# A change to a kernel

A Trainium2 kernel in raw Bass. Each change is traced through the code before it is run; then its result is given, and at the end why.

## The inputs

From the reference program:

~~~python
kernel_name = 'mk_seq_preln_d1_jaxref_r8_e5b9c1'
~~~

The reference program's inputs, by name, type and shape:

~~~text
L0_attn_query: float32 [2, 1024, 128]
L0_attn_W_qkv: float32 [384, 128]
L0_attn_b_qkv: float32 [384]
L0_attn_W_out: float32 [128, 128]
L0_attn_b_out: float32 [128]
L0_attn_quantum_weights: float32 [4, 8, 8]
L0_attn_photonic_phases: float32 [16, 128]
L0_attn_entanglement_gates: float32 [3, 8, 4]
L0_attn_superposition_logits: float32 [4]
L0_ffn_gate_w: float32 [64, 128]
L0_ffn_gate_bias: float32 [64]
L0_ffn_Wg: float32 [64, 88, 128]
L0_ffn_Wu: float32 [64, 88, 128]
L0_ffn_Wd: float32 [64, 128, 88]
L0_ffn_Sg: float32 [176, 128]
L0_ffn_Su: float32 [176, 128]
L0_ffn_Sd: float32 [128, 176]
~~~

## The kernel

This version passes the check below. Parts that the changes do not touch are left out, as marked.

~~~python
from contextlib import ExitStack
import numpy as np
import concourse.bass as bass
from concourse import mybir
F32 = mybir.dt.float32
F32R = mybir.dt.float32r
U32 = mybir.dt.uint32
I32 = mybir.dt.int32
ALU = mybir.AluOpType
ACT = mybir.ActivationFunctionType
AX = mybir.AxisListType
P = 128
T, E = 2048, 128
HEADS, D, CIRC, DEPTH = 8, 16, 4, 3
CHUNK = 512
NCHUNK = T // CHUNK
S = CHUNK // P
TILES = T // P
N4 = 4
NP = P // N4
NQ = 16
NE, NI, NG, TOPG, TOPK = 64, 88, 8, 4, 8
SCALING = D ** -0.5
LN_EPS = 1e-5
PI = float(np.pi)
TWO_PI_A = 6.28125
TWO_PI_B = float((np.array([2 * np.pi - TWO_PI_A], np.float32).view(np.uint32) & np.uint32(0xFFFFF000))
                 .view(np.float32)[0])
TWO_PI_C = float(2 * np.pi - TWO_PI_A - TWO_PI_B)
ROUND = 1.5 * 2.0 ** 23
PI_SAFE = 3.1415925
TAKEN = -3.0e38
HALVES = 2
HT = TILES // HALVES
SLOTS = P * P
GROUP = 4
GROUPS = P // GROUP
G_ROWS = GROUP * P
ROWS = NE * NI
MT = ROWS // P
D_EARLY, D_STEP, UP_STEP = 24, 8, 4
UP_COL = NE * E
FRONT_COL = D_EARLY * E
W_COLS = UP_COL + 2 * ROWS
W_PARTS = 1 + (NE - D_EARLY) // D_STEP + 2 * (MT // UP_STEP)
CEIL_SHIFT = 63.5 / P
BLANKS = SLOTS * E // (P * TILES * NE)
BLANKED = (((0, 6), (6, 10), (0, 0)), ((10, 16), (16, 21), (0, 0)), ((21, 27), (27, 32), (0, 0)), ((0, 0),) * DEPTH)
A_HALF, A_PREV, A_PHASE, A_PHASE2, A_CIRC = 0, 3, 6, 7, 8
NANG = 12
class Chain:
    def __init__(self, eng, sem):
        self.eng, self.sem, self.base, self.k = eng, sem, 0, 0
    def start(self, base):
        self.base, self.k = base, 0
    def step(self, ins):
        ins.then_inc(self.sem, 1)
        self.k += 1
        return self.k
    def after(self, k):
        self.eng.wait_ge(self.sem, self.base + k)
    def link(self, ins):
        self.after(self.step(ins))
# ... lines 64 to 72 stand in the diff
def build(nc, x_d, wqkv_d, bqkv_d, wout_d, bout_d, qw_d, phase_d, gates_d, logit_d,
          gw_d, gbias_d, wpack_d, out_d):
    x_rows = x_d.rearrange("b s e -> (b s) e")
    out_rows = out_d.rearrange("b s e -> (b s) e")
    def dram(name, shape):
        return nc.dram_tensor(name, shape, F32, kind="Internal").ap()
    v_d = dram("v_rows", [T, E])
    k_d = dram("k_strips", [NCHUNK, S, HEADS, D, 2, P])
    q_d = dram("q_strips", [NCHUNK, S, 2, HEADS, D, 2, P])
    y_d = dram("y_rows", [NCHUNK, NQ, HEADS, D, P // S])
    slots_d = [dram(f"slot_rows{h}", [SLOTS, E]) for h in range(HALVES)]
    with ExitStack() as whole:
        def sem(name):
            return whole.enter_context(nc.semaphore(name))
        def keep(name, shape, dt=F32):
            return whole.enter_context(nc.sbuf_tensor(name, shape, dt))
        x = keep("x", [P, TILES, E])
        ident = keep("ident", [P, P])
        wall = keep("wall", [P, W_COLS])
        xn2 = keep("xn2", [P, TILES, E])
        rw = keep("rw", [P, TILES, NE])
        pos = keep("pos", [P, TILES, NE])
        pos8 = keep("pos8", [P, TILES, 8])
        rows8 = keep("rows8", [P, TILES * 8], U32)
        tile_col = keep("tile_col", [1, 2, HALVES * P], I32)
        groups_due = keep("groups_due", [1, NCHUNK, 8], U32)
        w_loaded, slots_filled = sem("w_loaded"), [sem(f"slots_filled{h}") for h in range(HALVES)]
        bank = [whole.enter_context(nc.psum_tensor(f"bank{n}", [P, 512], F32)) for n in range(8)]
        attention(nc, x_rows, wqkv_d, bqkv_d, wout_d, bout_d, qw_d, phase_d, gates_d, logit_d,
                  gw_d, gbias_d, v_d, k_d, q_d, y_d, wpack_d, slots_d, out_rows, wall, w_loaded, x, xn2, rw,
                  pos, pos8, rows8, tile_col, groups_due, slots_filled, ident, bank)
def attention(nc, x_rows, wqkv_d, bqkv_d, wout_d, bout_d, qw_d, phase_d, gates_d, logit_d,
              gw_d, gbias_d, v_d, k_d, q_d, y_d, wpack_d, slots_d, out_rows, wall, w_loaded, x, xn2, rw,
              pos, pos8, rows8, tile_col, groups_due, slots_filled, ident, bank):
    with ExitStack() as ctx:
        def sb(name, shape, dt=F32):
            return ctx.enter_context(nc.sbuf_tensor(name, shape, dt))
        def sem(name):
            return ctx.enter_context(nc.semaphore(name))
        front_at = [FRONT_COL]
        def front(*shape):
            n = int(np.prod(shape))
            a = front_at[0]
            front_at[0] = a + n
            assert front_at[0] <= W_COLS
            flat = wall[:, a:a + n]
            if len(shape) == 1:
                return flat
            names = "abc"[:len(shape)]
            return flat.rearrange(f"p ({' '.join(names)}) -> p {' '.join(names)}",
                                  **{k: m for k, m in zip(names, shape)})
        wqkv = front(3 * E)
        bqkv = front(3 * E)
        gwt = sb("gwt", [E, NE])
        gbias = sb("gbias", [P, NE])
        wout = sb("wout", [P, E])
        wout_in = front(E)
        bout = sb("bout", [P, E])
        qw = sb("qw", [P, CIRC])
        logit = sb("logit", [P, CIRC])
        phase = sb("phase", [P, 1])
        gates = sb("gates", [P, DEPTH, 2, 2])
        own_head = sb("own_head", [P, 1])
        shift = front(P)
        stay = front(P)
        maps = front(DEPTH, 3, P)
        ang = sb("ang", [P, 2, NANG])
        turns = sb("turns", [P, 2, NANG])
        sc = sb("sc", [P, 2, NANG])
        gain = sb("gain", [P, DEPTH, 2])
        first = sb("first", [P, 2, 2])
        ratio = sb("ratio", [P, CIRC])
        coef = sb("coef", [P, CIRC])
        coef_t = sb("coef_t", [P, CIRC])
        sup = sb("sup", [P, CIRC])
        sup_s = sb("sup_s", [P, 4])
        eps = sb("eps", [P, 2])
        tick = sb("tick", [P, 16])
        pair_sum = sb("pair_sum", [P, 48])
        pair_back = sb("pair_back", [P, 8, P])
        before = sb("before", [P, NG, NG])
# ... lines 154 to 275 left out
             "tile_e_ready", "tile_row_ps", "tile_row_ready", "last8_ready", "last1_ready", "last_ps", "due_ready"))
        sh_w = sb("sh_w", [P, 2, 3, P])
        sh_act = [sb(f"sh_act{n}", [P, CHUNK]) for n in range(2)]
        sh_hid_home = sb("sh_hid", [P, 2 * CHUNK])
        sh_hid = [sh_hid_home[:, n * CHUNK:(n + 1) * CHUNK] for n in range(2)]
        sh_loaded, sh_gate_ps, sh_up_ps, sh_silu, sh_hid_ready, sh_down_ps, sh_added = (
            sem(n) for n in ("sh_loaded", "sh_gate_ps", "sh_up_ps", "sh_silu", "sh_hid_ready", "sh_down_ps",
                             "sh_added"))
        RING, X_RING, BACK, BATCH = 4, 8, 32, 4
        LAST = HALVES * GROUPS
        EARLY, IN_TAIL = 8, 6
        slot_x = kbd_home[:, :].rearrange("p (r t e) -> p r t e", r=X_RING, t=GROUP)
        slot_xT = amp_home[:, 0:2 * G_ROWS].rearrange("p (r n) -> p r n", r=2)
        hidT = amp_home[:, 2 * G_ROWS:4 * G_ROWS].rearrange("p (r n) -> p r n", r=2)
        gate = ex_home[:, 0:2 * GROUP * NI].rearrange("p (r t c) -> p r t c", r=2, t=GROUP)
        hid = sh_hid_home[:, 0:2 * GROUP * NI].rearrange("p (r t c) -> p r t c", r=2, t=GROUP)
        slot_y = qs_home[:, :].rearrange("p (r t e) -> p r t e", r=RING, t=GROUP)
        back = vbd_home[:, :].rearrange("p (r e) -> p r e", r=BACK)
        wk = sb("wk", [P, TILES, 8])
        match = mix[:, :].rearrange("p (k e) -> p k e", k=8)
        slot_x_in = [sem(f"slot_x_in{n}") for n in range(X_RING)]
        y_out = [sem(f"slot_y_out{n}") for n in range(RING)]
        back_in = [sem(f"back_in{n}") for n in range(BACK // BATCH)]
        slot_xT_ps, slot_xT_ready, up_ps, gate_ready, hid_ready, hidT_ps, hidT_ready, down_ps, slot_y_ready = (
            sem(n) for n in ("slot_xT_ps", "slot_xT_ready", "up_ps", "gate_ready", "hid_ready", "hidT_ps",
                             "hidT_ready", "down_ps", "slot_y_ready"))
        wk_ready, added, groups_stored, stored = (sem(n) for n in ("wk_ready", "added", "groups_stored", "stored"))
        PAIRS = S * 8
        ADD_FROM = (GROUPS - 6, GROUPS + 2, 2 * GROUPS - 6, LAST + 2)
        ADD_LAG = GROUPS - 2
        SHARED = (3, 0, 1, 2)
        LAST_FREE = NCHUNK * PAIRS - PAIRS + 2
        def backward(m):
            q, k, i = m // PAIRS, 7 - m % PAIRS // S, m % S
            return q, q * S + i, k
        def xT_bank(s):
            return 0 if s < EARLY else s % 2
        def up_bank(s):
            return 2 if s < EARLY else 2 + 2 * (s % 2)
        def tiles_sync(sp):
            def rows_of(d, s):
                g = s % GROUPS
                return d[s // GROUPS][g * G_ROWS:(g + 1) * G_ROWS, :].rearrange("(p t) e -> p t e", t=GROUP)
            def load(s):
                if s % GROUPS == 0:
                    sp.wait_ge(slots_filled[s // GROUPS], 16 * HT * 8)
                if s >= X_RING:
                    sp.wait_ge(slot_xT_ps, s - X_RING + 1)
                sp.dma_start(slot_x[:, s % X_RING, :, :], rows_of(slots_d, s)).then_inc(slot_x_in[s % X_RING], 16)
            def store(s):
                sp.wait_ge(slot_y_ready, s + 1)
                sp.dma_start(rows_of(slots_d, s), slot_y[:, s % RING, :, :]).then_inc(y_out[s % RING], 16)
            def landed(s):
                sp.wait_ge(y_out[s % RING], 16 * (s // RING + 1))
                sp.sem_inc(groups_stored, 1)
            sp.wait_ge(pat_ps, NCHUNK)
            for s in range(X_RING):
                load(s)
            for s in range(LAST):
                if s + X_RING < LAST:
                    load(s + X_RING)
                store(s)
                if s >= RING - 1:
                    landed(s - RING + 1)
            for s in range(LAST - RING + 1, LAST):
                landed(s)
            for n in range(TILES):
                sp.wait_ge(added, (n // S + 1) * PAIRS - S + n % S + 1)
                if n % S == 0:
                    sp.wait_ge(sh_added, SHARED.index(n // S) + 1)
                sp.dma_start(out_rows[n * P:(n + 1) * P, :], x[:, n, :]).then_inc(stored, 16)
            sp.wait_ge(stored, 16 * TILES)
        def tiles_gpsimd(pool):
            pool.wait_ge(due_ready, 1)
            pool.wait_ge(r_ps, 2 * NCHUNK)
            for m in range(NCHUNK * PAIRS):
                q, n, k = backward(m)
                if m % PAIRS == 0:
                    _, awaited = nc.values_load_multi_w_load_instructions(
                        groups_due[0:1, q, :], engines=(mybir.EngineType.Pool,), min_val=1, max_val=LAST)
# ... lines 356 to 361 stand in the diff
                nc.gpsimd.indirect_dma_start(out=back[:, m % BACK, :], out_offset=None, in_=slots_d[q // 2][:, :],
                                             in_offset=at_k).then_inc(back_in[m % BACK // BATCH], 16)
        def tiles_scalar(act):
            a_ = nc.scalar
            def transposed(s):
                act.wait_ge(slot_xT_ps, s + 1)
                if s >= 2:
                    act.wait_ge(up_ps, 2 * (s - 1))
                a_.activation(slot_xT[:, s % 2, :], bank[xT_bank(s)][:, :], ACT.Copy).then_inc(slot_xT_ready, 1)
            def silu(s):
                for b in range(2):
                    act.wait_ge(up_ps, 2 * s + b + 1)
                    if s >= 2:
                        act.wait_ge(hid_ready, 2 * (s - 2) + b + 1)
                    src = bank[up_bank(s) + b][:, 0:4 * NI].rearrange("p (t c) -> p t c", t=2)
                    a_.activation(gate[:, s % 2, 2 * b:2 * b + 2, :], src[:, :, 0:NI], ACT.Silu).then_inc(gate_ready, 1)
            def hidden_transposed(s):
                act.wait_ge(hidT_ps, s + 1)
                if s >= 2:
                    act.wait_ge(down_ps, s - 1)
                a_.activation(hidT[0:NI, s % 2, :], bank[6][0:NI, :], ACT.Copy).then_inc(hidT_ready, 1)
            def rows_out(s):
                act.wait_ge(down_ps, s + 1)
                if s >= RING:
                    act.wait_ge(y_out[s % RING], 16 * (s // RING))
                a_.activation(slot_y[:, s % RING, :, :].rearrange("p t e -> p (t e)"), bank[7][:, :], ACT.Copy)\
                    .then_inc(slot_y_ready, 1)
            def first():
                transposed(0)
            def second():
                transposed(1)
            def others():
                silu(0)
                for s in range(1, LAST + 1):
                    if s + 1 < LAST:
                        transposed(s + 1)
                    if s < LAST:
                        silu(s)
                    hidden_transposed(s - 1)
                    if 2 <= s < EARLY + 2:
                        rows_out(s - 2)
                shared()
            def shared():
                for n in range(2 * NCHUNK):
                    act.wait_ge(sh_gate_ps, n + 1)
                    if n >= 2:
                        act.wait_ge(sh_hid_ready, n - 1)
                    a_.activation(sh_act[n % 2][0:NI, :], bank[2 * (n % 2)][0:NI, :], ACT.Silu).then_inc(sh_silu, 1)
            return first, second, others
        def tiles_vector(dve):
            v = nc.vector
            def hidden(s):
                for b in range(2):
                    dve.wait_ge(gate_ready, 2 * s + b + 1)
                    if s >= 2:
                        dve.wait_ge(hidT_ps, s - 1)
                    src = bank[up_bank(s) + b][:, 0:4 * NI].rearrange("p (t c) -> p t c", t=2)
                    v.tensor_tensor(hid[:, s % 2, 2 * b:2 * b + 2, :], gate[:, s % 2, 2 * b:2 * b + 2, :],
                                    src[:, :, NI:2 * NI], ALU.mult).then_inc(hid_ready, 1)
            def rows_out(s):
                dve.wait_ge(down_ps, s + 1)
                if s >= RING:
                    dve.wait_ge(y_out[s % RING], 16 * (s // RING))
                v.tensor_copy(slot_y[:, s % RING, :, :].rearrange("p t e -> p (t e)"), bank[7][:, :])\
                    .then_inc(slot_y_ready, 1)
            def weights_of(u):
                n = u // 4
                if n and u % 4 == 0:
                    dve.wait_ge(wk_ready, 8 * n)
                for k in range(2 * (u % 4), 2 * (u % 4) + 2):
                    v.scalar_tensor_tensor(out=match[:, k, :], in0=pos[:, n, :], scalar=pos8[:, n, k:k + 1],
                                           in1=rw[:, n, :], op0=ALU.is_equal, op1=ALU.mult,
                                           accum_out=wk[:, n, k:k + 1]).then_inc(wk_ready, 1)
            def add_back(m):
                _, n, k = backward(m)
                if m == 0:
                    dve.wait_ge(wk_ready, 8 * TILES)
                if m >= S:
                    dve.wait_ge(added, m - S + 1)
                if m == LAST_FREE:
                    dve.wait_ge(sh_added, 1)
                if m % BATCH == 0:
                    dve.wait_ge(back_in[m % BACK // BATCH], 16 * BATCH * (m // BACK + 1))
                v.scalar_tensor_tensor(out=x[:, n, :], in0=back[:, m % BACK, :], scalar=wk[:, n, k:k + 1],
# ... lines 446 to 704 left out
                down_weights(a, a + D_STEP)
            for n, (step, count) in enumerate(((dm_ready, NCHUNK), (rz_ready, NCHUNK), (pr_ready, NCHUNK * 4),
                                               (lg_ready, NCHUNK - 1), (amp_ready, NCHUNK * 4 - 2),
                                               (amp_ready, NCHUNK * 4))):
                sp.wait_ge(step, count)
                up_weights(n)
            measured(NCHUNK - 1)
            up_weights(6)
            up_weights(7)
            for n, (step, count) in enumerate(((sel_ready, NCHUNK - 1), (place_ready, NCHUNK - 1), (x1_ready, NCHUNK))):
                sp.wait_ge(step, count)
                up_weights(8 + n)
            tiles_sync(sp)
        @block.gpsimd
        def _(pool):
            c = Chain(pool, pool_s)
            g = nc.gpsimd
            g.memset(tick[:, :], 0.0).then_inc(tick_set, 1)
            c.link(g.memset(ident[:, :], 0.0))
            c.link(g.affine_select(out=ident[:, :], in_=ident[:, :], compare_op=ALU.not_equal, fill=1.0,
                                   base=0, pattern=[[-1, P]], channel_multiplier=1))
            g.memset(tick[:, 2:3], 0.0).then_inc(ident_set, 1)
            c.link(g.memset(own_head[:, :], 1.0))
            c.link(g.affine_select(out=own_head[:, :], in_=own_head[:, :], compare_op=ALU.is_gt, fill=0.0,
                                   base=(HEADS - 1) * D, pattern=[[0, 1]], channel_multiplier=-1))
            g.memset(tick[:, 3:4], 0.0).then_inc(heads_set, 1)
            c.link(g.memset(shift[:, :], 0.0))
            c.link(g.affine_select(out=shift[:, :], in_=shift[:, :], compare_op=ALU.not_equal, fill=1.0,
                                   base=-D, pattern=[[-1, P]], channel_multiplier=1))
            c.link(g.affine_select(out=stay[:, :], in_=ident[:, :], compare_op=ALU.is_ge, fill=0.0,
                                   base=-(HEADS - 1) * D, pattern=[[0, P]], channel_multiplier=1))
            c.step(g.memset(pair_sum[:, 0:16], 0.0))
            c.step(g.memset(pair_sum[:, 32:48], 0.0))
            c.link(g.memset(pair_sum[:, 16:32], 1.0))
            pv = pair_sum[:, 16:32]
            c.link(g.affine_select(out=pv, in_=pv, compare_op=ALU.is_ge, fill=0.0, base=0,
                                   pattern=[[-8, 16]], channel_multiplier=1))
            c.link(g.affine_select(out=pv, in_=pv, compare_op=ALU.is_gt, fill=0.0, base=8,
                                   pattern=[[8, 16]], channel_multiplier=-1))
            c.link(g.memset(pair_back[:, :, :], 1.0))
            c.link(g.affine_select(out=pair_back[:, :, :], in_=pair_back[:, :, :], compare_op=ALU.is_ge, fill=0.0,
                                   base=0, pattern=[[P, 8], [1, P]], channel_multiplier=-8))
            c.link(g.affine_select(out=pair_back[:, :, :], in_=pair_back[:, :, :], compare_op=ALU.is_gt, fill=0.0,
                                   base=8, pattern=[[-P, 8], [-1, P]], channel_multiplier=8))
            c.link(g.memset(circ[:, :, :], 0.0))
            cv = circ[:, :, :].rearrange("p c (q i) -> p c q i", q=4)
            for q in range(CIRC):
                c.link(g.affine_select(out=cv[:, q], in_=cv[:, q], compare_op=ALU.not_equal, fill=1.0,
                                       base=-8 * q, pattern=[[-32, 4], [-1, 8]], channel_multiplier=1))
            c.link(g.memset(before[:, :, :], 1.0))
            c.link(g.affine_select(out=before[:, :, :], in_=before[:, :, :], compare_op=ALU.is_gt, fill=0.0,
                                   base=0, pattern=[[1, NG], [-1, NG]], channel_multiplier=0))
            c.link(g.memset(eps[:, 0:1], LN_EPS))
            c.link(g.memset(eps[:, 1:2], 1e-12))
            g.memset(score[:, :, :], 0.0)
            g.memset(choice[:, :, :, :], 0.0).then_inc(consts, 1)
            for s in range(S):
                for h in range(0, HEADS, HEADS // 2):
                    ins = g.memset(kbd[:, s, h:h + HEADS // 2, :], 0.0)
            ins.then_inc(zeroed, 1)
            for n in range(0, TILES, TILES // 2):
                k = c.step(g.memset(pos[:, n:n + TILES // 2, :], 0.0))
            c.after(k)
            def blank_slots(n):
                h, a = n // BLANKS, n % BLANKS
                blank = slots_d[h].rearrange("(a p r) e -> a p (r e)", a=BLANKS, p=P)
                g.dma_start(blank[a], pos[:, :, :].rearrange("p n e -> p (n e)")).then_inc(slots_blank[h], 16)
            c.link(g.memset(ones[:, :], 1.0))
            c.link(g.memset(upper[:, :], 1.0))
            c.link(g.affine_select(out=upper[:, :], in_=upper[:, :], compare_op=ALU.is_gt, fill=0.0,
                                   base=0, pattern=[[1, P]], channel_multiplier=-1))
            g.iota(tile_i[:, :], pattern=[[0, 1]], base=0, channel_multiplier=1).then_inc(upper_set, 1)
            g.tensor_tensor(maps[:, 0, 0, :], shift[:, :], stay[:, :], ALU.add).then_inc(map0_ready, 1)
            def blanks(f, k):
                if BLANKED[f][k][0] < BLANKED[f][k][1]:
                    for w in "qk":
                        pool.wait_ge(ctrl_ready[w], f * DEPTH + k + 1)
                for n in range(*BLANKED[f][k]):
                    blank_slots(n)
            def slots_out(m):
# ... lines 785 to 791 stand in the diff
                pool.wait_ge(xn_ready, f * S + S)
                g.tensor_tensor(tick[:, 12 + f:13 + f], tick[:, 2:3], tick[:, 2:3], ALU.add)
                xi = x[:, bass.ds(f * S, S), :]
                g.tensor_tensor(xi, xi, bout[:, :].unsqueeze(1).to_broadcast([P, S, E]), ALU.add).then_inc(biased, 1)
            def stages(f=None, b=None, w=None):
                if f is not None:
                    for k in range(DEPTH):
                        blanks(f, k)
                    bias(f)
            stages(f=0)
            stages(f=1, b=0)
            for j in range(NCHUNK - 2):
                stages(f=j + 2, b=j + 1, w=j)
            for m in range(NCHUNK):
                slots_out(m)
            tiles_gpsimd(pool)
        @block.vector
        def _(dve):
            v = nc.vector
            c = Chain(dve, dve_s)
            def carry():
                v.tensor_copy(tick[:, 1:2], tick[:, 0:1])
            def moments(n, st, mv, rt, var):
                carry()
                for s in range(S):
                    k = c.step(v.bn_stats(st[:, s, :], x[:, bass.ds(n * S + s, 1), :].rearrange("p a e -> p (a e)")))
                c.after(k)
                carry()
                for s in range(S):
                    k = c.step(v.bn_aggr(mv[:, s, :], st[:, s, :]))
                c.after(k)
                v.tensor_scalar(rt[:, :], mv[:, :, 1], LN_EPS, None, ALU.add).then_inc(var, 1)
            def normalise(n, mv, rt, std, rstd, std_ready, dst, ready):
                dve.wait_ge(std_ready, n + 1)
                c.link(v.reciprocal(rstd[:, :], std[:, :]))
                c.link(v.tensor_tensor(rt[:, :], rt[:, :], rstd[:, :], ALU.mult))
                c.link(v.tensor_tensor(rt[:, :], rt[:, :], rstd[:, :], ALU.mult))
                c.link(v.tensor_scalar(rt[:, :], rt[:, :], -0.5, 1.5, ALU.mult, ALU.add))
                c.link(v.tensor_tensor(rstd[:, :], rstd[:, :], rt[:, :], ALU.mult))
                for s in range(S):
                    to = dst[:, n * S + s, :] if dst is xn2 else dst[:, s, :]
                    v.tensor_scalar(to, x[:, bass.ds(n * S + s, 1), :].rearrange("p a e -> p (a e)"),
                                    mv[:, s, 0:1], rstd[:, s:s + 1], ALU.subtract, ALU.mult).then_inc(ready, 1)
            def project(f):
                for s in range(S):
                    dve.wait_ge(qkv_ps, f * S + s + 1)
                    v.tensor_tensor(qkv[:, s, :, :].rearrange("p h d -> p (h d)"), bank[(3, 4, 5, 2)[s]][:, 0:3 * E],
                                    bqkv[:, :], ALU.add).then_inc(qkv_ready, 1)
            def norms(f):
                dve.wait_ge(sq_ready, f + 1)
                c.link(v.tensor_reduce(ss[:, :], sq[:, :, :, :].rearrange("p s h d -> p (s h) d"), AX.X, ALU.add))
                v.tensor_scalar(ss[:, :], ss[:, :], 1e-24, None, ALU.max).then_inc(ss_ready, 1)
            def encode(f):
                dve.wait_ge(norm_ready, f + 1)
                c.link(v.reciprocal(rn[:, :], rn[:, :]))
                rnv = rn[:, :].rearrange("p (s h) -> p s h", s=S)
                for a in range(3):
                    h0 = a * HEADS
                    part = qkv[:, :, h0:h0 + HEADS, :]
                    ins = v.tensor_tensor(part, part,
                                          rnv[:, :, h0:h0 + HEADS].unsqueeze(3).to_broadcast([P, S, HEADS, D]),
                                          ALU.mult)
                    if a < 2:
                        ins.then_inc(qk_ready, 1)
                    else:
                        c.link(ins)
            def sign_values(f):
                vals = qkv[:, :, 2 * HEADS:3 * HEADS, :]
                c.link(v.tensor_reduce(vs[:, :, :], vals.rearrange("p s h d -> p s d h"), AX.X, ALU.add))
                c.link(v.tensor_scalar(vg[:, :, :], vs[:, :, :], 0.0, 2.0, ALU.is_ge, ALU.mult))
                c.link(v.tensor_scalar(vg[:, :, :], vg[:, :, :], 1.0, None, ALU.subtract))
                if has_before(f):
                    dve.wait_ge(v_stored, f * 16)
                v.tensor_tensor(vsg[:, :, :, :], vals,
                                vg[:, :, :].unsqueeze(2).to_broadcast([P, S, HEADS, D]), ALU.mult)\
                    .then_inc(vsg_ready, 1)
            def controls(f, k):
                for w in "qk":
                    dve.wait_ge(sqr_ready[w], f * (DEPTH - 1) + k)
                    v.tensor_tensor(ctrl[w][:, :], sqr[w, "x"], sqr[w, "y"], ALU.add).then_inc(ctrl_ready[w], 1)
# ... lines 872 to 990 left out
            def slots(m):
                old, tiles = m % 2, slice(m * S, (m + 1) * S)
# ... lines 993 to 996 left out
                if old:
# ... lines 998 to 1003 left out
                c.link(v.tensor_scalar(pages[:, old, :], filled[:, old, :], ROUND, None, ALU.add))
                c.link(v.tensor_scalar(pages[:, old, :], pages[:, old, :], ROUND, None, ALU.subtract))
                if old:
# ... lines 1007 to 1020 left out
                if old:
# ... lines 1022 to 1026 left out
                if old:
# ... lines 1028 to 1031 left out
            def rows_of_slots(m):
                old, tiles = m % 2, slice(m * S, (m + 1) * S)
# ... lines 1034 to 1043 left out
                v.tensor_tensor(rows8[:, m * S * 8:(m + 1) * S * 8], at_hi[:, :], at[:, :], ALU.bitwise_or)\
# ... lines 1045 to 1047 left out
                if not old:
# ... lines 1049 to 1138 left out
            def stages(f, b=None, w=None):
# ... lines 1140 to 1176 left out
                if w is not None:
                    normalise(w, mv2, rt2, stdb, rstd2, std2, xn2, xn2_ready)
# ... lines 1179 to 1222 left out
            normalise(NCHUNK - 2, mv2, rt2, stdb, rstd2, std2, xn2, xn2_ready)
# ... lines 1224 to 1233 left out
            normalise(NCHUNK - 1, mv2, rt2, stdb, rstd2, std2, xn2, xn2_ready)
# ... lines 1235 to 1390 left out
        def _(pe):
            t = nc.tensor
            def transpose_x(n, bk, src, ready, ps):
# ... lines 1394 to 1398 left out
                if src is xn2 and n == 2:
                    pe.wait_ge(place_ready, n)
                for s in range(S):
                    at = src[:, n * S + s, :] if src is xn2 else src[:, s, :]
# ... lines 1403 to 1555 left out
            def stages(f, b=None, w=None):
# ... lines 1557 to 1586 left out
                if w is not None:
                    transpose_x(w, bank[6], xn2, xn2_ready, xn2T_ps)
# ... lines 1589 to 1609 left out
            transpose_x(NCHUNK - 2, bank[5], xn2, xn2_ready, xn2T_ps)
# ... lines 1611 to 1618 left out
            transpose_x(NCHUNK - 1, bank[4], xn2, xn2_ready, xn2T_ps)
# ... lines 1620 to 1676 left out
~~~

## The check

Each version is built for the chip and then run in the instruction-level simulator with its race detector on. The run must end, and the outputs must be finite and agree with the reference within bounds. A version can fail by a data race, a semaphore race, a deadlock, NaN or inf, wrong values, a read of memory that it has not written, or a refusal by the build. The simulator fills memory that was never written with NaN and refuses most reads of bytes that still belong to an earlier tile. The race detector takes semaphore waits and drains, with what follows from them, as order. Queue order serves between TensorE's matmuls and transposes, except in the row-tile case below; on another engine it does not order a compute instruction's write after an earlier compute instruction's read, whatever the distance. It also counts as data races, when nothing orders them, two engines on one PSUM bank and 32-partition quadrant, reads included; two matmuls from different row tiles of one tiling mode into one bank and quadrant; and two Pool instructions in which different Q7 cores both read or both write the same 16 partitions, the cores being counted from each operand's start partition. A wait on an engine's compute instruction covers its earlier compute instructions. Most reads of SBUF or PSUM bytes last written under another tensor's name are refused, padding included.

## Change 1, to the kernel above

~~~diff
--- before.py
+++ after.py
@@ -64,9 +64,13 @@
 QUARTERS = ((0, 6), (2, 7), (1, 0), (3, 1))
 def has_before(n):
     return not (isinstance(n, int) and n == 0)
-def scatter(g, m, slots_d, rows8, xn2, slots_filled):
+REST = 8
+def scatter(pool, g, m, slots_d, rows8, xn2, slots_filled):
     for i in range(m * S, (m + 1) * S):
         for k in range(8):
+            begun = (i - m // 2 * 2 * S) * 8 + k
+            if begun and begun % REST == 0:
+                pool.wait_ge(slots_filled[m // 2], 16 * begun)
             at_k = bass.IndirectOffsetOnAxis(ap=rows8[:, i * 8 + k:i * 8 + k + 1], axis=0)
             g.indirect_dma_start(out=slots_d[m // 2][:, :], out_offset=at_k, in_=xn2[:, i, :], in_offset=None)\
                 .then_inc(slots_filled[m // 2], 16)
@@ -356,6 +360,9 @@
                 if m % S == 0:
                     pool.wait_ge(groups_stored, awaited[k])
                     pool.nop(nofuse=True)
+                if m and m % REST == 0:
+                    for old in range(m - REST, m, BATCH):
+                        pool.wait_ge(back_in[old % BACK // BATCH], 16 * BATCH * (old // BACK + 1))
                 if m >= BACK:
                     pool.wait_ge(added, m - BACK + 1)
                 at_k = bass.IndirectOffsetOnAxis(ap=rows8[:, n * 8 + k:n * 8 + k + 1], axis=0)
@@ -785,7 +792,7 @@
                 if m % 2 == 0:
                     pool.wait_ge(slots_blank[m // 2], 16 * BLANKS)
                 pool.wait_ge(rows_ready, m + 1)
-                scatter(g, m, slots_d, rows8, xn2, slots_filled)
+                scatter(pool, g, m, slots_d, rows8, xn2, slots_filled)
             def bias(f):
                 if not has_before(f):
                     pool.wait_ge(tables_ready, 1)
~~~

### Trace

1. Hunk by hunk.
 - Hunk 1 adds `REST = 8`, gives `scatter` a leading `pool` argument, and adds a wait on `slots_filled[m // 2]` before some scatter DMAs.
 - Hunk 2 adds, in the gather loop of `tiles_gpsimd`, waits on two `back_in` semaphores when `m` is a nonzero multiple of 8.
 - Hunk 3 passes `pool` at the call in `slots_out`.
 - No buffer, shape, PSUM bank, index operand or increment is altered.

2. Names.
 - `pool` at the call is the parameter of the enclosing `def _(pool)` under `@block.gpsimd`.
 - `scatter` uses `S` and `REST`, both at module level.
 - `tiles_gpsimd` uses `back_in`, `BACK` and `BATCH`, bound in `attention` before the engine blocks: `RING, X_RING, BACK, BATCH = 4, 8, 32, 4`, and `back_in = [sem(...) for n in range(BACK // BATCH)]`, which gives eight semaphores.
 - `m` comes from `for m in range(NCHUNK): slots_out(m)` and is a Python integer, so `begun` and its modulus are build-time integers.

3. Scatter counts. Here S is 4 and `begun = (i - m // 2 * 2 * S) * 8 + k`.
 - m=0: i is 0..3, subtracting 0, so `begun` is 0..31.
 - m=1: i is 4..7, still subtracting 0, so 32..63.
 - m=2: i is 8..11, subtracting 8, so 0..31 on `slots_filled[1]`.
 - m=3: 32..63.
 - Thus `begun` is exactly the number of DMAs already issued on that half's semaphore. At m=0, i=1, k=0 the wait is 128 with eight DMAs issued. At m=1, i=4, k=0 it is 512 with 32 issued. The last, at i=7, k=0, is 896 with 56 issued.

4. Can a scatter wait pass early, or never? Each DMA carries `.then_inc(slots_filled[m // 2], 16)`. The Trainium skill's DMA page warns that a shared semaphore may fill from a later DMA's partial completions. Here no later DMA has been issued when the wait runs, because the same queue issues it after the wait. The value can therefore be reached only when every earlier DMA has posted its full 16. The wait depends on nothing except DMAs already started, so it ends.

5. Does the other reader of `slots_filled` still agree? `load` on SP waits for `16 * HT * 8` with HT=8, which is 1024, or 64 DMAs of 16. No increment was added or removed, so the final total remains 1024. Waits only read the value.

6. Gather counts. At m=8, `range(0, 8, 4)` gives old=0 and 4: `back_in[0]` and `back_in[1]`, each to 64.
 - At m=32: old=24 and 28, slots 6 and 7, each to 64.
 - At m=40: old=32 and 36, slots 0 and 1, each to 128.
 - At m=120, the last: old=112 and 116, slots 4 and 5, `old // BACK` is 3, target 256.
 - The gathers increment `back_in[m % BACK // BATCH]` by 16, four per batch per turn. After turn r the total is 64(r+1), which equals each target.

7. Could a later turn's increments meet one of these targets? Batch `old` is used again at gather old+32, while the waits stand at old+8 or old+4 on the same queue. The next turn is issued afterwards, so only the intended increments can satisfy them. The Vector wait, `16 * BATCH * (m // BACK + 1)`, has the same targets and is unchanged. Turn r+1 of a batch is still held by `added, m - BACK + 1`.

8. Is there a cycle across engines? Vector's `add_back` waits for `back_in`; Pool's older waits are `groups_stored` and `added`. The new waits require only completion of gathers m-8..m-1, whose own conditions Pool has already passed. No completion needs Vector to consume anything. For m=8 the gathers 0..7 write `back` slots 0..7, and nothing needs `added` before they land. Delaying Pool adds no edge from another engine into Pool.

9. Neighbours on the queue. The `groups_stored` wait with its `pool.nop(nofuse=True)` still precedes the gather, and the new waits stand between it and `added`. At m=32 the order is `groups_stored`, nop, `back_in[6]`, `back_in[7]`, `added >= 1`, gather. Consecutive `wait_ge` calls already occur in `blanks` for both letters, and these use plain integers. No wait was removed, so no old ordering is lost.

10. Data accesses. The scatter still reads `xn2` and `rows8` after `pool.wait_ge(rows_ready, m + 1)` and, for even m, the `slots_blank` wait. The gathers keep their addresses and destination slots. The lines that feed these operands are partly left out, but neither hunk moves those reads earlier.

11. Weighing. The changes only throttle outstanding Pool DMAs to eight. The riskiest new point is the wait on `slots_filled` across m=0 to m=1; it is closed by `begun` counting from the half's first tile, with 512 after 32 DMAs. The forecast is a pass.

Verdict before the run: it passes the check (chance of passing: 95 in 100).

### Result

The version passed the check. It also gave the right result on a Trainium2 chip.

## Why change 1 passed

A near version failed with a semaphore race:

~~~text
SemaphoreRace: Pool (I-857) waits for semaphore $101 slots_filled0 >= 16, which can be met by Pool (I-851) (incremented it to 16) and also by Pool (I-854) (incremented it to 32): on hardware the wait may pass after either.
~~~

From that version to this one:

~~~diff
--- before.py
+++ after.py
@@ -65,11 +65,11 @@
 def has_before(n):
     return not (isinstance(n, int) and n == 0)
-IN_FLIGHT = 2
+REST = 8
 def scatter(pool, g, m, slots_d, rows8, xn2, slots_filled):
     for i in range(m * S, (m + 1) * S):
         for k in range(8):
             begun = (i - m // 2 * 2 * S) * 8 + k
-            if begun >= IN_FLIGHT:
-                pool.wait_ge(slots_filled[m // 2], 16 * (begun - IN_FLIGHT + 1))
+            if begun and begun % REST == 0:
+                pool.wait_ge(slots_filled[m // 2], 16 * begun)
             at_k = bass.IndirectOffsetOnAxis(ap=rows8[:, i * 8 + k:i * 8 + k + 1], axis=0)
             g.indirect_dma_start(out=slots_d[m // 2][:, :], out_offset=at_k, in_=xn2[:, i, :], in_offset=None)\
@@ -361,7 +361,7 @@
                     pool.wait_ge(groups_stored, awaited[k])
                     pool.nop(nofuse=True)
-                if m >= IN_FLIGHT:
-                    old = m - IN_FLIGHT
-                    pool.wait_ge(back_in[old % BACK // BATCH], 16 * (old // BACK * BATCH + old % BATCH + 1))
+                if m and m % REST == 0:
+                    for old in range(m - REST, m, BATCH):
+                        pool.wait_ge(back_in[old % BACK // BATCH], 16 * BATCH * (old // BACK + 1))
                 if m >= BACK:
                     pool.wait_ge(added, m - BACK + 1)
~~~

The easiest place to break is a wait on a semaphore that several DMAs in flight raise. The Trainium skill's DMA page says such DMAs finish independently, and a wait can be filled by a later one's partial completions.

The scatter condition `if begun and begun % REST == 0` with target `16 * begun` avoids this. When Pool waits for 128, exactly eight scatters have been issued on that half's semaphore, so the target is the full total and only all eight reach it. The wait precedes the next scatter in code order.

The near version waited for `16 * (begun - IN_FLIGHT + 1)` with `IN_FLIGHT = 2`. At `begun` = 2 that is 16, with two scatters already issued. The message names that case: I-857 waits for `slots_filled0 >= 16`, which I-851 or I-854 can meet. That either can meet it is the message's rule.

The gather hunk follows the same rule. Each `back_in` semaphore takes four gathers per turn, and `16 * BATCH * (old // BACK + 1)` is the full total then issued, 64 for the first turn. The near version's gather wait at `m` = 2 asked `back_in[0]` for 16 with two issued; the same fault is likely there, but the message does not name it.

The trace in hindsight. Step 4 decided it: the target equals everything issued so far, so no later DMA can fill it. Step 7 does the same for the gathers.

Step 11 is false where it says the changes "only throttle outstanding Pool DMAs to eight". The last wait of a half is at `begun` = 56, so its scatters 56 to 63 may still be in flight when the other half's first eight are issued without a wait on the first half: up to sixteen scatters. Blank-slot DMAs on `slots_blank[1]` do not add to those sixteen, because `pool.wait_ge(slots_blank[m // 2], 16 * BLANKS)` at m=2 waits for them before the second half's first scatter. The verdict does not rest on this bound.

The result settles the doubts about a cycle and about the new waits in the checker, and the chip run gave right values.

To carry over. When a wait is added to limit DMAs in flight on a shared semaphore, check that its target equals the total of all increments issued on it by then, or that the increments beyond the target are ordered after those it counts; otherwise a target short of that total can be met by the wrong DMA.
